# A change to a kernel

A Trainium2 kernel in Tile for eight cores. Each change is traced through the code before it is run; then its result is given, and at the end why.

## The inputs

From the reference program:

~~~python
kernel_name = 'mk_recurrent_d1_jaxref_r8_1aa4d4'
_drawn_inputs = setup_float32
def setup_float32(seed: int=0):
    np.random.seed(seed)
    _w = jnp.asarray
    def _L0_attn_setup():
        import jax, jax.numpy as jnp
        import numpy as np
        DIM = 128
        DIM_HEADS = 128
        HEADS = 8
        DHEAD = DIM_HEADS // HEADS
        EPS = 1e-06
        def _l2norm(t, axis=-1):
            n = jnp.sqrt(jnp.sum(t * t, axis=axis, keepdims=True))
            return t / jnp.maximum(n, 1e-12)
        key = jax.random.key(0)
        k1, k2, k3 = jax.random.split(key, 3)
        x = jax.random.normal(k1, (8, 512, DIM), dtype=jnp.float32)
        norm_weight = jnp.ones((DIM,), dtype=jnp.float32)
        w_qkv = jax.random.normal(k2, (3 * DIM_HEADS, DIM), dtype=jnp.float32) * (1.0 / np.sqrt(DIM))
        temperature = jnp.zeros((HEADS, 1, 1), dtype=jnp.float32)
        w_out = jax.random.normal(k3, (DIM, DIM_HEADS), dtype=jnp.float32) * (1.0 / np.sqrt(DIM_HEADS))
        return {'x': x, 'norm_weight': norm_weight, 'w_qkv': w_qkv, 'temperature': temperature, 'w_out': w_out}
    _L0_attn_in = _L0_attn_setup()
    def _L0_ffn_setup():
        import jax, jax.numpy as jnp
        import numpy as np
        B, S, D, E, F = (2, 256, 128, 8, 512)
        key = jax.random.key(0)
        ks = jax.random.split(key, 4)
        return {'hidden_states': jax.random.normal(ks[0], (B, S, D), dtype=jnp.float32), 'Wr': jax.random.normal(ks[1], (D, E), dtype=jnp.float32) * (1.0 / np.sqrt(D)), 'W1': jax.random.normal(ks[2], (E, D, F), dtype=jnp.float32) * (1.0 / np.sqrt(D)), 'b1': jnp.zeros((E, F), dtype=jnp.float32), 'W2': jax.random.normal(ks[3], (E, F, D), dtype=jnp.float32) * (1.0 / np.sqrt(F)), 'b2': jnp.zeros((E, D), dtype=jnp.float32)}
    _L0_ffn_in = _L0_ffn_setup()
    _d = {'L0_attn_x': _L0_attn_in['x'], 'L0_attn_norm_weight': _L0_attn_in['norm_weight'], 'L0_attn_w_qkv': _L0_attn_in['w_qkv'], 'L0_attn_temperature': _L0_attn_in['temperature'], 'L0_attn_w_out': _L0_attn_in['w_out'], 'L0_ffn_Wr': _L0_ffn_in['Wr'], 'L0_ffn_W1': _L0_ffn_in['W1'], 'L0_ffn_b1': _L0_ffn_in['b1'], 'L0_ffn_W2': _L0_ffn_in['W2'], 'L0_ffn_b2': _L0_ffn_in['b2']}
    _x0 = _d['L0_attn_x']
    _d['L0_attn_x'] = jax.random.normal(jax.random.fold_in(jax.random.key(0), 1), (2, 1024, 128), dtype=_x0.dtype)
    del _x0
    return _d
def setup_float32(seed=0):
    import zlib
    import numpy as np
    out = dict(_drawn_inputs(seed))
    spreads = {'L0_attn_norm_weight': (1.0, 0.6),
     'L0_attn_temperature': (0.0, 2.0),
     'L0_ffn_b1': (0.0, 0.8),
     'L0_ffn_b2': (0.0, 0.8)}
    factors = {}
    for name, (base, spread) in spreads.items():
        noise = np.random.default_rng([zlib.crc32(name.encode()), seed]).standard_normal(out[name].shape)
        drawn = base * np.exp(spread * noise) if base else spread * noise
        out[name] = jnp.asarray(drawn.astype(out[name].dtype))
    for name, factor in factors.items():
        out[name] = (out[name] * factor).astype(out[name].dtype)
    return out
def setup_inputs():
    return {k: jnp.asarray(v).astype(jnp.bfloat16) for k, v in setup_float32(0).items()}
~~~

## The kernel

This version passes the check below.

~~~python
from contextlib import ExitStack
from concourse import bass, mybir
from concourse.libnrt import get_dma_mask_from_physical, logical_to_physical_core_id, PhysicalAddress
F32 = mybir.dt.float32
F16 = mybir.dt.float16
BF = mybir.dt.bfloat16
I32 = mybir.dt.int32
ACT = mybir.ActivationFunctionType
ALU = mybir.AluOpType
AX = mybir.AxisListType
ENG = mybir.EngineType
NE, FF, D, C = 8, 512, 128, 64
NS = NE * C
def input_shard_spec():
    return {"L0_attn_x": ("core_a", ("core_b", "hbm"), None)}
def kernel(tc, ins, outs):
    nc = tc.nc
    x, out = ins["L0_attn_x"], outs[0]
    wr, w1, w2 = ins["L0_ffn_Wr"], ins["L0_ffn_W1"], ins["L0_ffn_W2"]
    b1, b2 = ins["L0_ffn_b1"], ins["L0_ffn_b2"]
    wqkv, wout = ins["L0_attn_w_qkv"], ins["L0_attn_w_out"]
    nw, temp = ins["L0_attn_norm_weight"], ins["L0_attn_temperature"]
    V, S, G, T = nc.vector, nc.scalar, nc.gpsimd, nc.tensor
    with (
        tc.sbuf_pool(name="wk", bufs=1) as wk,
        tc.psum_pool(name="ps", bufs=8) as psp,
        tc.manual_schedule(engines={ENG.PE, ENG.Activation, ENG.DVE, ENG.Pool, ENG.SP}),
    ):
        def mm(o, l, r, **k):
            k.setdefault("start", True)
            k.setdefault("stop", True)
            T.matmul(o, lhsT=l, rhs=r, **k)
        def psum(shape, dt, name):
            return psp.tile(shape, dt, name=name, tag="ps")
        def sb(shape, dt, name):
            return wk.tile(shape, dt, name=name)
        x_sb = sb([128, 2, D], BF, "x_sb")
        wr_sb = sb([128, NE], BF, "wr_sb")
        wq_sb = sb([128, 3, D], BF, "wq_sb")
        wo_sb = sb([64, 2, D], BF, "wo_sb")
        b1w = sb([16, FF], BF, "b1w")
        b2r = sb([NE, D], BF, "b2r")
        nw_sb = sb([128, 1], BF, "nw_sb")
        tp_sb = sb([128, 1], BF, "tp_sb")
        w1_sb = [sb([128, 2, FF], BF, f"w1_{k}") for k in range(4)]
        w2_sb = [sb([128, 2, 4, D], BF, f"w2_{k}") for k in range(4)]
        nc.sync.dma_start(out=x_sb[:], in_=x.rearrange("o (p j) d -> p (o j) d", j=2))
        nc.sync.dma_start(out=wr_sb[:], in_=wr[:, :])
        nc.sync.dma_start(out=wq_sb[:], in_=wqkv.rearrange("(p t) c -> p t c", t=3))
        b1v = b1[:, :]
        for k in range(4):
            nc.sync.dma_start(out=w1_sb[k][:], in_=w1[2 * k:2 * k + 2].rearrange("e d f -> d e f"))
            if k == 0:
                nc.sync.dma_start(out=b1w[:, 0:FF - 1], in_=bass.AP(tensor=b1v.tensor, offset=b1v.offset,
                                                                   ap=[[1, 2], [FF, NE], [1, FF - 1]]))
            if k == 1:
                tv = temp[:, :, 0]
                nc.sync.dma_start(out=tp_sb[:], in_=bass.AP(tensor=tv.tensor, offset=tv.offset, ap=[[1, 8], [0, 16], [1, 1]]))
        nc.sync.dma_start(out=wo_sb[:], in_=wout.rearrange("(p t) c -> p t c", t=2))
        nc.sync.dma_start(out=b2r[:], in_=b2[:, :])
        for k in range(2):
            nc.sync.dma_start(out=w2_sb[k][:], in_=w2[2 * k:2 * k + 2].rearrange("e (p c) d -> p e c d", c=4))
        NP = 34
        gall = sb([128, 8, NP], F32, "gall")
        every = sb([128, 8, 2 * D], BF, "every")
        ident = sb([128, 128], BF, "ident")
        ones = sb([128, 128], BF, "ones")
        nones = sb([128, 128], BF, "nones")
        cm = sb([128, 128], BF, "cm")
        tri = sb([128, 128], BF, "tri")
        eps = sb([128, 2], F32, "eps")
        ee = sb([128, 1], F32, "ee")
        ev = sb([128, 2], F32, "ev")
        ncap = sb([1, 1], F32, "ncap")
        G.dma_start(out=nw_sb[:], in_=nw.rearrange("(p o) -> p o", o=1))
        V.memset(ident[:], 1.0)
        V.memset(eps[:, 0:1], 1e-5)
        V.memset(eps[:, 1:2], 1e-11)
        V.memset(tri[:], -1.0)
        V.memset(cm[:], 1.0 / 128.0)
        V.memset(ones[:], 1.0)
        V.memset(nones[:], -1.0)
        V.memset(ee[:], 2.718281828459045)
        V.memset(ev[:], -0.5)
        V.memset(ncap[:], -float(C))
        V.memset(every[:, 1:8, :], 0.0)
        pid = V.partition_id()
        bsel = V.snap(pid - pid % 4).with_bounds(min_val=0, max_val=4)
        warm = sb([1, 2], F32, "warm")
        S.activation(warm[:, 0:1], eps[0:1, 0:1], ACT.Sqrt)
        G.affine_select(out=ident[:], in_=ident[:], compare_op=ALU.is_equal, fill=0.0, base=0,
                        pattern=[[-1, 128]], channel_multiplier=1)
        base = sb([1, 2, NE], BF, "base")
        G.iota(base[:], pattern=[[0, 2], [-256, NE]], base=2048, channel_multiplier=0, allow_small_or_imprecise_dtypes=True)
        G.affine_select(out=tri[:], in_=tri[:], compare_op=ALU.is_ge, fill=0.0, base=-1,
                        pattern=[[1, 128]], channel_multiplier=-1)
        ion = sb([128, NE, C], F16, "ion")
        G.iota(ion[:], pattern=[[-256, NE], [-1, C]], base=2048, channel_multiplier=0, allow_small_or_imprecise_dtypes=True)
        eb = sb([16, 2, 2, 4, C], BF, "eb")
        def fill_eb(fn, h):
            for q in range(2):
                i0 = 8 * q + 4 * h
                fn(eb[:, h, q], ident[0:16, i0:i0 + 4].rearrange("a (b o) -> a b o", o=1).broadcast_to([16, 4, C]))
        fill_eb(S.copy, 0)
        bl8 = sb([128, 8], BF, "bl8")
        G.memset(bl8[:], 1.0)
        G.affine_select(out=bl8[:], in_=bl8[:], compare_op=ALU.is_ge, fill=0.0, base=0,
                        pattern=[[-16, 8]], channel_multiplier=1)
        G.affine_select(out=bl8[:], in_=bl8[:], compare_op=ALU.is_ge, fill=0.0, base=15,
                        pattern=[[16, 8]], channel_multiplier=-1)
        first_exchange = ExitStack()
        cc = first_exchange.enter_context(tc.collective(replica_groups=[list(range(8))], shared_outs=[gall[:]], sems=1))
        nwf = sb([128, 1], F32, "nwf")
        G.tensor_copy(nwf[:], nw_sb[:])
        fill_eb(G.tensor_copy, 1)
        st = sb([128, 2, 6], F32, "st")
        mv = sb([128, 2, 2], F32, "mv")
        mean, var = mv[:, :, 0], mv[:, :, 1]
        pp = psum([128, 2, NE], F32, "p_p")
        pxT = psum([128, 256], BF, "p_xT")
        pw = psum([128, NE], F32, "p_w")
        for j in range(2):
            T.transpose(pxT[:, j * 128:(j + 1) * 128], x_sb[:, j, :], ident[:])
            V.bn_stats(st[:, j, :], x_sb[:, j, :])
        mm(pw[:], cm[:], wr_sb[:])
        mm(pp[:], ones[0:1, :], base[:], stop=False)
        xT = sb([128, 256], BF, "xT")
        S.copy(xT[:], pxT[:])
        wrc = sb([128, 2, NE], BF, "wrc")
        wrf = sb([128, NE], F32, "wrf")
        xc = sb([128, 2, D], BF, "xc")
        V.bn_aggr(mv[:, 0, :], st[:, 0, :])
        V.tensor_tensor(wrc[:, 0, :], wr_sb[:], pw[:], ALU.subtract)
        V.bn_aggr(mv[:, 1, :], st[:, 1, :])
        V.tensor_tensor(wrf[:], wr_sb[:], pw[:], ALU.subtract)
        V.tensor_scalar(xc[:, 0, :], x_sb[:, 0, :], mv[:, 0, 0:1], None, ALU.subtract)
        V.tensor_tensor(wrc[:, 1, :], wrf[:], wrc[:, 0, :], ALU.subtract)
        V.tensor_scalar(xc[:, 1, :], x_sb[:, 1, :], mv[:, 1, 0:1], None, ALU.subtract)
        pwT = psum([128, 3, D], BF, "p_wT")
        for t in range(3):
            T.transpose(pwT[:, t, :], wq_sb[:, t, :], ident[:])
        pl = psum([128, 2, NE], F32, "p_l")
        for j in range(2):
            for i in range(2):
                mm(pl[:, j, :], xT[:, j * 128:(j + 1) * 128], wrc[:, i, :], start=i == 0, stop=i == 1)
        pxc = psum([128, 256], BF, "p_xcT")
        for j in range(2):
            T.transpose(pxc[:, j * 128:(j + 1) * 128], xc[:, j, :], ident[:])
        sd = sb([128, 2, 2], F32, "sd")
        S.activation(sd[:, 0, :], var, ACT.Sqrt, bias=eps[:, 0:1])
        S.activation(sd[:, 1, :], var, ACT.Sqrt, bias=eps[:, 1:2], scale=1.0 + 1e-6)
        wT = sb([128, 3 * D], BF, "wT")
        wTv = wT[:].rearrange("c (p t) -> c t p", t=3)
        S.mul(wTv[:, :, 0:86], pwT[:, :, 0:86], nwf[:])
        xcT = sb([128, 256], BF, "xcT")
        S.copy(xcT[:], pxc[:])
        lc = sb([128, 2, NE], F32, "lc")
        S.copy(lc[:], pl[:])
        mx = sb([128, 2, 1], F32, "mx")
        V.reduce_max(mx[:, :, 0], pl[:], axis=AX.X)
        rs = sb([128, 2, 2], F32, "rs")
        V.reciprocal(rs[:], sd[:])
        mask = sb([128, 2, NE], BF, "mask")
        V.tensor_tensor(mask[:], pl[:], mx[:].broadcast_to([128, 2, NE]), ALU.is_equal)
        mm(pp[:], tri[:], mask[:], start=False, stop=False)
        mm(pp[:, 1, :], nones[:], mask[:, 0, :], start=False)
        pct = psum([1, NE], F32, "p_ct")
        for j in range(2):
            mm(pct[:], ones[:, 0:1], mask[:, j, :], start=j == 0, stop=j == 1)
        xn = sb([128, 2, D], BF, "xn")
        for j in range(2):
            V.tensor_scalar(xn[:, j, :], xc[:, j, :], rs[:, 0, j:j + 1], None, ALU.mult)
        over = sb([1, NE], F32, "over")
        flag = sb([1, 1], F32, "flag")
        S.activation(over[:], pct[:], ACT.Relu, bias=ncap[:], accum_out=flag[:])
        cd = sb([128, 2, NE], F32, "cd")
        code = sb([128, 2], F32, "code")
        for j in range(2):
            V.tensor_tensor_reduce(out=cd[:, j, :], in0=pp[:, j, :], in1=mask[:, j, :], scale=1.0, scalar=0.0,
                                   op0=ALU.mult, op1=ALU.max, accum_out=code[:, j:j + 1])
        def bank(ph, h, cp):
            mm(ph[:], b1w[:, 2 * cp:FF - 1:4], eb[:, h], stop=False)
        phs = {}
        pqk = [psum([128, 2 * D], F32, f"p_qk{j}") for j in range(2)]
        qk = sb([128, 2, 2, D], BF, "qk")
        for j in range(2):
            mm(pqk[j][:], xcT[:, j * 128:(j + 1) * 128], wT[:, 0:2 * D])
            S.mul(qk[:, j].rearrange("p t c -> p (t c)"), pqk[j][:], rs[:, 1, j:j + 1])
        phs[0, 0] = psum([128, 2, 256], F32, "ph00")
        bank(phs[0, 0], 0, 0)
        S.mul(wTv[:, :, 86:128], pwT[:, :, 86:128], nwf[:])
        S.activation(warm[:, 1:2], eps[0:1, 0:1], ACT.Gelu)
        oh = sb([128, 2, NS], BF, "oh")
        ionf = ion[:].rearrange("p e c -> p (e c)")
        def one_hot(h, j):
            s = slice(h * 256, h * 256 + 256)
            V.tensor_scalar(oh[:, j, s], ionf[:, s], code[:, j:j + 1], None, ALU.is_equal)
        sq = sb([128, 2, 2, D], BF, "sq")
        one_hot(0, 0)
        one_hot(0, 1)
        one_hot(1, 0)
        for j in range(2):
            V.tensor_mul(sq[:, j], qk[:, j], qk[:, j])
        one_hot(1, 1)
        own = sb([128, 2, 1], F32, "own")
        far = sb([128, 2, 16], F32, "far")
        onb = sb([128, 2, 16], F32, "onb")
        G.tensor_tensor(own[:, :, 0], bl8[:, 0:2], bl8[:, 2:4], ALU.add)
        G.tensor_tensor(own[:, :, 0], own[:, :, 0], bl8[:, 4:6], ALU.add)
        G.tensor_tensor(own[:, :, 0], own[:, :, 0], bl8[:, 6:8], ALU.add)
        G.tensor_scalar(far[:], own[:].broadcast_to([128, 2, 16]), 1e14, -1e14, ALU.mult, ALU.add)
        G.tensor_scalar(onb[:], own[:].broadcast_to([128, 2, 16]), -1e30, 1e30, ALU.mult, ALU.add)
        G.tensor_scalar(onb[:], onb[:], 1.0, None, ALU.max)
        ly = sb([128, 2, NE], F32, "ly")
        for j in range(2):
            G.tensor_scalar(ly[:, j, :], lc[:, j, :], mx[:, j, :], rs[:, 0, j:j + 1], ALU.subtract, ALU.mult)
        tpf = sb([128, 1], F32, "tpf")
        G.tensor_copy(tpf[:], tp_sb[:])
        et = sb([128, 1], F32, "et")
        G.tensor_tensor(et[:], ee[:], tpf[:], ALU.pow)
        def gather(ps, o_, h):
            for j in range(2):
                mm(ps[:], xn[:, j, :], o_[:, j, h * 256:(h + 1) * 256], start=j == 0, stop=j == 1)
        psel = [psum([128, 256], F32, f"p_sel{h}") for h in range(2)]
        gather(psel[0], oh, 0)
        pS = psum([128, 32], F32, "p_s")
        pN = psum([128, 2], F32, "p_n")
        for j in range(2):
            for g in range(4):
                s = slice(32 * g, 32 * g + 32)
                mm(pS[s, :], qk[:, j, 0, s], qk[:, j, 1, s], start=j == 0, stop=j == 1)
        for t in range(2):
            for j in range(2):
                mm(pN[:, t:t + 1], sq[:, j, t, :], ones[:, 0:1], start=j == 0, stop=j == 1)
        gather(psel[1], oh, 1)
        pay = sb([128, NP], F32, "pay")
        V.tensor_tensor(pay[:, 0:32], pS[:], far[:].rearrange("p b j -> p (b j)"), ALU.add)
        V.tensor_copy(pay[:, 32:34], pN[:])
        inc = cc.remote_dma_broadcast_einops(gall[:], pay[:], remote_sem=cc.sems[0], repeat="R p f -> S p R f")
        V.tensor_copy(w2_sb[2][0:1, 0, 0, 0:1], pay[0:1, 0:1])
        nc.sync.dma_start(out=w2_sb[2][:], in_=w2[4:6].rearrange("e (p c) d -> p e c d", c=4))
        for h in range(2):
            nc.sync.dma_start(out=w2_sb[3][:, h], in_=w2[6 + h].rearrange("(p c) d -> p c d", c=4))
        xs = sb([128, NS], BF, "xs")
        for h in range(2):
            V.tensor_copy(xs[:, h * 256:h * 256 + 256], psel[h][:])
        accd = sb([128, 2, D], BF, "accd")
        G.memset(accd[:], 0.0)
        cc.wait_inc(cc.sems[0], inc, acquire=[gall[:]])
        first_exchange.close()
        th = sb([128, 2, NE], F32, "th")
        S.activation(th[:], ly[:], ACT.Tanh, scale=0.5)
        ht = sb([128, 2, 4, 256], BF, "ht")
        def up(ph, ht_, xs_, h, cp):
            for q in range(2):
                c = 2 * cp + q
                for e in range(4 * h, 4 * h + 4):
                    s = slice((e - 4 * h) * C, (e - 4 * h) * C + C)
                    mm(ph[:, q, s], w1_sb[e // 2][:, e % 2, c::4], xs_[:, e * C:e * C + C], start=False,
                       stop=q == 1 and e % 4 == 3)
            S.activation(ht_[:, h, 2 * cp:2 * cp + 2, :], ph[:], ACT.Gelu)
        def transposed(po_, o_, q):
            for k in range(2):
                for j in range(2):
                    T.transpose(po_[:, k, j, :], o_[:, j, (2 * q + k) * 128:(2 * q + k + 1) * 128], ident[:])
        oht = sb([128, 4, 2, 128], BF, "oht")
        vT = sb([128, 256], BF, "vT")
        woT = sb([128, D], BF, "woT")
        poh = [psum([128, 2, 2, 128], BF, f"p_oh{q}") for q in range(2)]
        transposed(poh[0], oh, 0)
        V.tensor_copy(oht[:, 0:2], poh[0][:])
        up(phs[0, 0], ht, xs, 0, 0)
        phs[0, 1] = psum([128, 2, 256], F32, "ph01")
        bank(phs[0, 1], 0, 1)
        up(phs[0, 1], ht, xs, 0, 1)
        phs[1, 0] = psum([128, 2, 256], F32, "ph10")
        bank(phs[1, 0], 1, 0)
        up(phs[1, 0], ht, xs, 1, 0)
        phs[1, 1] = psum([128, 2, 256], F32, "ph11")
        bank(phs[1, 1], 1, 1)
        up(phs[1, 1], ht, xs, 1, 1)
        pv = psum([128, 256], F32, "p_v")
        mm(pv[:], wT[:, 2 * D:3 * D], xcT[:])
        pwo = psum([128, 2, 64], BF, "p_wo")
        for t in range(2):
            T.transpose(pwo[:, t, :], wo_sb[:, t, :], ident[0:64, 0:64])
        transposed(poh[1], oh, 1)
        dn = sb([128, 2, NE], F32, "dn")
        ex = sb([128, 2, NE], F32, "ex")
        pm = sb([128, 2], F32, "pm")
        cf = sb([128, 2], F32, "cf")
        V.tensor_scalar(dn[:], th[:], -1.0, 1.0, ALU.mult, ALU.add)
        V.reciprocal(dn[:], dn[:])
        V.scalar_tensor_tensor(ex[:], th[:], 1.0, dn[:], ALU.add, ALU.mult)
        V.reduce_sum(pm[:], ex[:], axis=AX.X)
        gs = sb([128, NP], F32, "gs")
        n2 = sb([128, 2], F32, "n2")
        rn = sb([128, 2], F32, "rn")
        V.reduce_sum(gs[:, 32:34], gall[:, bass.ds(bsel, 4), 32:34].rearrange("p r f -> p f r"), axis=AX.X)
        V.tensor_scalar(n2[:], gs[:, 32:34], 1e-24, None, ALU.max)
        G.tensor_tensor(rn[:], n2[:], ev[:], ALU.pow)
        V.reduce_sum(gs[:, 0:32], gall[:, bass.ds(bsel, 4), 0:32].rearrange("p r f -> p f r"), axis=AX.X)
        V.reciprocal(pm[:], pm[:])
        hp = sb([128, 2], F32, "hp")
        V.tensor_scalar(hp[:], pm[:], 0.5, None, ALU.mult)
        V.tensor_tensor(cf[:], hp[:], rs[:, 1, :], ALU.mult)
        V.tensor_copy(vT[:], pv[:])
        V.tensor_copy(woT[:].rearrange("c (p t) -> c t p", t=2), pwo[:])
        rk = sb([128, 32], F32, "rk")
        V.transpose(rk[:], rn[:, 1:2].broadcast_to([128, 32]))
        rq = sb([128, 1], F32, "rq")
        V.tensor_scalar(rq[:], rn[:, 0:1], et[:], 0.5, ALU.mult, ALU.mult)
        sim = sb([128, 32], F32, "sim")
        smx = sb([128, 2], F32, "smx")
        V.tensor_tensor_reduce(out=sim[:], in0=gs[:, 0:32], in1=rk[:], scale=rq[:], scalar=-3e38, op0=ALU.mult,
                               op1=ALU.max, accum_out=smx[:, 0:1])
        V.tensor_scalar(smx[:, 1:2], smx[:, 0:1], -1.0, None, ALU.mult)
        tt = sb([128, 32], F32, "tt")
        S.activation(tt[:], sim[:], ACT.Tanh, bias=smx[:, 1:2])
        V.tensor_copy(oht[:, 2:4], poh[1][:])
        dd = sb([128, 32], F32, "dd")
        V.scalar_tensor_tensor(dd[:], tt[:], -1.0, onb[:].rearrange("p b j -> p (b j)"), ALU.mult, ALU.add)
        V.reciprocal(dd[:], dd[:])
        ex2 = sb([128, 32], F32, "ex2")
        sm = sb([128, 1], F32, "sm")
        V.scalar_tensor_tensor(ex2[:], tt[:], 1.0, dd[:], ALU.add, ALU.mult, accum_out=sm[:])
        V.reciprocal(sm[:], sm[:])
        at = sb([128, 32], BF, "at")
        V.tensor_scalar(at[:], ex2[:], sm[:], None, ALU.mult)
        y = sb([128, 4, D], BF, "y")
        def down(po, ht_, k):
            mm(po[:], eb[0:8, k // 2, 0, (2 * k) % 4:(2 * k) % 4 + 2].rearrange("a b c -> a (b c)"), b2r[:], stop=False)
            for c in range(4):
                for h in range(2):
                    s = (2 * k + h) % 4 * C
                    mm(po[h * 64:h * 64 + 64, :], ht_[:, k // 2, c, s:s + C], w2_sb[k][:, h, c, :], start=False, stop=c == 3)
        po = []
        acc = []
        for k in range(4):
            po.append(psum([128, D], F32, f"po{k}"))
            down(po[k], ht, k)
            S.copy(y[:, k, :], po[k][:])
        acc = [psum([128, D], F32, f"acc{j}") for j in range(2)]
        for j in range(2):
            mm(acc[j][:], ident[:], accd[:, j, :], stop=False)
        for k in range(3):
            for j in range(2):
                mm(acc[j][:], oht[:, k, j, :], y[:, k, :], start=False, stop=False)
        p1 = psum([128, 128], F32, "p_t1")
        for g in range(4):
            s = slice(32 * g, 32 * g + 32)
            mm(p1[s, :], at[s, :], woT[s, :])
        t1 = sb([128, 128], BF, "t1")
        V.tensor_copy(t1[:], p1[:])
        for j in range(2):
            mm(acc[j][:], oht[:, 3, j, :], y[:, 3, :], start=False)
        p3 = [psum([128, D], F32, f"p_so{j}") for j in range(2)]
        for j in range(2):
            mm(p3[j][:], vT[:, j * 128:(j + 1) * 128], t1[:])
        tz = sb([128, 2, D], F32, "tz")
        g = sb([128, 2, D], F32, "g")
        o = sb([128, 2, D], BF, "o")
        for j in range(2):
            S.activation(tz[:, j, :], acc[j][:], ACT.Tanh, scale=hp[:, j:j + 1])
        for j in range(2):
            V.scalar_tensor_tensor(tz[:, j, :], tz[:, j, :], 1.0, acc[j][:], ALU.add, ALU.mult)
        for j in range(2):
            V.scalar_tensor_tensor(g[:, j, :], p3[j][:], cf[:, j:j + 1], tz[:, j, :], ALU.mult, ALU.mult)
        for j in range(2):
            V.tensor_add(o[:, j, :], g[:, j, :], x_sb[:, j, :])
        of = o[:].rearrange("p j d -> p (j d)")
        ov = out.rearrange("b t d -> (b t d)").rearrange("(r p f) -> p r f", r=8, p=128)
        nc.sync.dma_start(out=ov[:, 0, :], in_=of)
        with tc.collective(replica_groups=[list(range(8))], shared_outs=[every[:]], sems=2) as cc:
            for arm in tc.SwitchCoreId([ENG.Pool], n=128):
                lg = arm.logical
                first, r = lg - lg % 8, lg % 8
                def phys(q):
                    return logical_to_physical_core_id(first + q, arm.node_id_4, trn_type="TRN2")
                if r:
                    pa = PhysicalAddress.from_phys(phys(0), node_id=arm.node_id_4)
                    cc.remote_dma(every[:, r, :], of, remote_sem=cc.sems[r // 4], pid=pa.pnc, routing_id=pa.rid,
                                  dma_engine_mask=get_dma_mask_from_physical(phys(r), phys(0)))
                else:
                    cc.wait_entry_barrier(synchronizes=[every[:]])
                    for half in range(2):
                        n = sum(bin(get_dma_mask_from_physical(phys(q), phys(0))).count("1")
                                for q in range(max(1, half * 4), half * 4 + 4))
                        cc.wait_inc(cc.sems[half], n, acquire=[every[:, half * 4:half * 4 + 4, :]])
        nc.sync.dma_start(out=ov[:, 1:4, :], in_=every[:, 1:4, :])
        nc.sync.dma_start(out=ov[:, 4:8, :], in_=every[:, 4:8, :])
~~~

## The check

Each version is built for the chip and then run in the instruction-level simulator with its race detector on. The run must end, and the outputs must be finite and agree with the reference within bounds. A version can fail by a data race, a semaphore race, a deadlock, NaN or inf, wrong values, a read of memory that it has not written, or a refusal by the build. The simulator fills memory that was never written with NaN and refuses most reads of bytes that still belong to an earlier tile. Tile gives a tile its slot at its first write; tiles of one tag take their slots in the order in which the code first writes them, while other ready work may be reordered; a deadlock over slots is found when the kernel is built.

## Change 1, to the kernel above

~~~diff
--- before.py
+++ after.py
@@ -38,26 +38,26 @@
         wr_sb = sb([128, NE], BF, "wr_sb")
         wq_sb = sb([128, 3, D], BF, "wq_sb")
         wo_sb = sb([64, 2, D], BF, "wo_sb")
-        b1w = sb([16, FF], BF, "b1w")
-        b2r = sb([NE, D], BF, "b2r")
+        b1w = sb([128, FF], BF, "b1w")
+        b2r = sb([128, D], BF, "b2r")
         nw_sb = sb([128, 1], BF, "nw_sb")
         tp_sb = sb([128, 1], BF, "tp_sb")
         w1_sb = [sb([128, 2, FF], BF, f"w1_{k}") for k in range(4)]
         w2_sb = [sb([128, 2, 4, D], BF, f"w2_{k}") for k in range(4)]
+        G.dma_start(out=nw_sb[:], in_=nw.rearrange("(p o) -> p o", o=1))
+        G.memset(b2r[:], 0.0)
         nc.sync.dma_start(out=x_sb[:], in_=x.rearrange("o (p j) d -> p (o j) d", j=2))
         nc.sync.dma_start(out=wr_sb[:], in_=wr[:, :])
         nc.sync.dma_start(out=wq_sb[:], in_=wqkv.rearrange("(p t) c -> p t c", t=3))
-        b1v = b1[:, :]
         for k in range(4):
             nc.sync.dma_start(out=w1_sb[k][:], in_=w1[2 * k:2 * k + 2].rearrange("e d f -> d e f"))
-            if k == 0:
-                nc.sync.dma_start(out=b1w[:, 0:FF - 1], in_=bass.AP(tensor=b1v.tensor, offset=b1v.offset,
-                                                                   ap=[[1, 2], [FF, NE], [1, FF - 1]]))
+            if k < 2:
+                nc.sync.dma_start(out=b1w[32 * k:32 * k + 8, :], in_=b1[:, :])
             if k == 1:
                 tv = temp[:, :, 0]
                 nc.sync.dma_start(out=tp_sb[:], in_=bass.AP(tensor=tv.tensor, offset=tv.offset, ap=[[1, 8], [0, 16], [1, 1]]))
         nc.sync.dma_start(out=wo_sb[:], in_=wout.rearrange("(p t) c -> p t c", t=2))
-        nc.sync.dma_start(out=b2r[:], in_=b2[:, :])
+        nc.sync.dma_start(out=b2r[0:NE, :], in_=b2[:, :])
         for k in range(2):
             nc.sync.dma_start(out=w2_sb[k][:], in_=w2[2 * k:2 * k + 2].rearrange("e (p c) d -> p e c d", c=4))
         NP = 34
@@ -72,7 +72,6 @@
         ee = sb([128, 1], F32, "ee")
         ev = sb([128, 2], F32, "ev")
         ncap = sb([1, 1], F32, "ncap")
-        G.dma_start(out=nw_sb[:], in_=nw.rearrange("(p o) -> p o", o=1))
         V.memset(ident[:], 1.0)
         V.memset(eps[:, 0:1], 1e-5)
         V.memset(eps[:, 1:2], 1e-11)
@@ -96,23 +95,31 @@
                         pattern=[[1, 128]], channel_multiplier=-1)
         ion = sb([128, NE, C], F16, "ion")
         G.iota(ion[:], pattern=[[-256, NE], [-1, C]], base=2048, channel_multiplier=0, allow_small_or_imprecise_dtypes=True)
-        eb = sb([16, 2, 2, 4, C], BF, "eb")
-        def fill_eb(fn, h):
-            for q in range(2):
-                i0 = 8 * q + 4 * h
-                fn(eb[:, h, q], ident[0:16, i0:i0 + 4].rearrange("a (b o) -> a b o", o=1).broadcast_to([16, 4, C]))
-        fill_eb(S.copy, 0)
+        eb8 = sb([128, 8, 1], F32, "eb8")
+        eb = sb([128, 8, C], BF, "eb")
+        V.reduce_sum(eb8[:, :, 0], ident[:].rearrange("p (g r) -> p r g", g=4)[:, 0:8, :], axis=AX.X)
+        S.copy(eb[:], eb8[:].broadcast_to([128, 8, C]))
+        nwf = sb([128, 1], F32, "nwf")
+        G.tensor_copy(nwf[:], nw_sb[:])
+        for c in range(2, 4):
+            G.dma_start(out=b1w[32 * c:32 * c + 8, :], in_=b1[:, :])
         bl8 = sb([128, 8], BF, "bl8")
         G.memset(bl8[:], 1.0)
         G.affine_select(out=bl8[:], in_=bl8[:], compare_op=ALU.is_ge, fill=0.0, base=0,
                         pattern=[[-16, 8]], channel_multiplier=1)
         G.affine_select(out=bl8[:], in_=bl8[:], compare_op=ALU.is_ge, fill=0.0, base=15,
                         pattern=[[16, 8]], channel_multiplier=-1)
+        own = sb([128, 2, 1], F32, "own")
+        far = sb([128, 2, 16], F32, "far")
+        onb = sb([128, 2, 16], F32, "onb")
+        G.tensor_tensor(own[:, :, 0], bl8[:, 0:2], bl8[:, 2:4], ALU.add)
+        G.tensor_tensor(own[:, :, 0], own[:, :, 0], bl8[:, 4:6], ALU.add)
+        G.tensor_tensor(own[:, :, 0], own[:, :, 0], bl8[:, 6:8], ALU.add)
+        G.tensor_scalar(far[:], own[:].broadcast_to([128, 2, 16]), 1e14, -1e14, ALU.mult, ALU.add)
+        G.tensor_scalar(onb[:], own[:].broadcast_to([128, 2, 16]), -1e30, 1e30, ALU.mult, ALU.add)
+        G.tensor_scalar(onb[:], onb[:], 1.0, None, ALU.max)
         first_exchange = ExitStack()
         cc = first_exchange.enter_context(tc.collective(replica_groups=[list(range(8))], shared_outs=[gall[:]], sems=1))
-        nwf = sb([128, 1], F32, "nwf")
-        G.tensor_copy(nwf[:], nw_sb[:])
-        fill_eb(G.tensor_copy, 1)
         st = sb([128, 2, 6], F32, "st")
         mv = sb([128, 2, 2], F32, "mv")
         mean, var = mv[:, :, 0], mv[:, :, 1]
@@ -154,14 +161,15 @@
         S.mul(wTv[:, :, 0:86], pwT[:, :, 0:86], nwf[:])
         xcT = sb([128, 256], BF, "xcT")
         S.copy(xcT[:], pxc[:])
-        lc = sb([128, 2, NE], F32, "lc")
-        S.copy(lc[:], pl[:])
         mx = sb([128, 2, 1], F32, "mx")
         V.reduce_max(mx[:, :, 0], pl[:], axis=AX.X)
         rs = sb([128, 2, 2], F32, "rs")
         V.reciprocal(rs[:], sd[:])
         mask = sb([128, 2, NE], BF, "mask")
         V.tensor_tensor(mask[:], pl[:], mx[:].broadcast_to([128, 2, NE]), ALU.is_equal)
+        lc = sb([128, 2, NE], F32, "lc")
+        S.copy(lc[:], pl[:])
+        S.mul(wTv[:, :, 86:128], pwT[:, :, 86:128], nwf[:])
         mm(pp[:], tri[:], mask[:], start=False, stop=False)
         mm(pp[:, 1, :], nones[:], mask[:, 0, :], start=False)
         pct = psum([1, NE], F32, "p_ct")
@@ -178,17 +186,24 @@
         for j in range(2):
             V.tensor_tensor_reduce(out=cd[:, j, :], in0=pp[:, j, :], in1=mask[:, j, :], scale=1.0, scalar=0.0,
                                    op0=ALU.mult, op1=ALU.max, accum_out=code[:, j:j + 1])
-        def bank(ph, h, cp):
-            mm(ph[:], b1w[:, 2 * cp:FF - 1:4], eb[:, h], stop=False)
         phs = {}
         pqk = [psum([128, 2 * D], F32, f"p_qk{j}") for j in range(2)]
         qk = sb([128, 2, 2, D], BF, "qk")
         for j in range(2):
             mm(pqk[j][:], xcT[:, j * 128:(j + 1) * 128], wT[:, 0:2 * D])
             S.mul(qk[:, j].rearrange("p t c -> p (t c)"), pqk[j][:], rs[:, 1, j:j + 1])
-        phs[0, 0] = psum([128, 2, 256], F32, "ph00")
-        bank(phs[0, 0], 0, 0)
-        S.mul(wTv[:, :, 86:128], pwT[:, :, 86:128], nwf[:])
+        def banks(phs):
+            for q in range(2):
+                for g in range(4):
+                    h, cp = g // 2, g % 2
+                    r = slice(32 * g, 32 * g + 8)
+                    mm(phs[h, cp][:, q, :], b1w[r, 2 * cp + q::4], eb[r, 4 * h:4 * h + 4, :], start=q == 0, stop=False)
+        pv = psum([128, 256], F32, "p_v")
+        mm(pv[:], wT[:, 2 * D:3 * D], xcT[:])
+        for h in range(2):
+            for cp in range(2):
+                phs[h, cp] = psum([128, 2, 256], F32, f"ph{h}{cp}")
+        banks(phs)
         S.activation(warm[:, 1:2], eps[0:1, 0:1], ACT.Gelu)
         oh = sb([128, 2, NS], BF, "oh")
         ionf = ion[:].rearrange("p e c -> p (e c)")
@@ -196,21 +211,14 @@
             s = slice(h * 256, h * 256 + 256)
             V.tensor_scalar(oh[:, j, s], ionf[:, s], code[:, j:j + 1], None, ALU.is_equal)
         sq = sb([128, 2, 2, D], BF, "sq")
+        vT = sb([128, 256], BF, "vT")
         one_hot(0, 0)
         one_hot(0, 1)
+        V.tensor_mul(sq[:, 0], qk[:, 0], qk[:, 0])
         one_hot(1, 0)
-        for j in range(2):
-            V.tensor_mul(sq[:, j], qk[:, j], qk[:, j])
+        V.tensor_mul(sq[:, 1], qk[:, 1], qk[:, 1])
         one_hot(1, 1)
-        own = sb([128, 2, 1], F32, "own")
-        far = sb([128, 2, 16], F32, "far")
-        onb = sb([128, 2, 16], F32, "onb")
-        G.tensor_tensor(own[:, :, 0], bl8[:, 0:2], bl8[:, 2:4], ALU.add)
-        G.tensor_tensor(own[:, :, 0], own[:, :, 0], bl8[:, 4:6], ALU.add)
-        G.tensor_tensor(own[:, :, 0], own[:, :, 0], bl8[:, 6:8], ALU.add)
-        G.tensor_scalar(far[:], own[:].broadcast_to([128, 2, 16]), 1e14, -1e14, ALU.mult, ALU.add)
-        G.tensor_scalar(onb[:], own[:].broadcast_to([128, 2, 16]), -1e30, 1e30, ALU.mult, ALU.add)
-        G.tensor_scalar(onb[:], onb[:], 1.0, None, ALU.max)
+        V.tensor_copy(vT[:], pv[:])
         ly = sb([128, 2, NE], F32, "ly")
         for j in range(2):
             G.tensor_scalar(ly[:, j, :], lc[:, j, :], mx[:, j, :], rs[:, 0, j:j + 1], ALU.subtract, ALU.mult)
@@ -264,26 +272,17 @@
                 for j in range(2):
                     T.transpose(po_[:, k, j, :], o_[:, j, (2 * q + k) * 128:(2 * q + k + 1) * 128], ident[:])
         oht = sb([128, 4, 2, 128], BF, "oht")
-        vT = sb([128, 256], BF, "vT")
         woT = sb([128, D], BF, "woT")
         poh = [psum([128, 2, 2, 128], BF, f"p_oh{q}") for q in range(2)]
         transposed(poh[0], oh, 0)
         V.tensor_copy(oht[:, 0:2], poh[0][:])
-        up(phs[0, 0], ht, xs, 0, 0)
-        phs[0, 1] = psum([128, 2, 256], F32, "ph01")
-        bank(phs[0, 1], 0, 1)
-        up(phs[0, 1], ht, xs, 0, 1)
-        phs[1, 0] = psum([128, 2, 256], F32, "ph10")
-        bank(phs[1, 0], 1, 0)
-        up(phs[1, 0], ht, xs, 1, 0)
-        phs[1, 1] = psum([128, 2, 256], F32, "ph11")
-        bank(phs[1, 1], 1, 1)
-        up(phs[1, 1], ht, xs, 1, 1)
-        pv = psum([128, 256], F32, "p_v")
-        mm(pv[:], wT[:, 2 * D:3 * D], xcT[:])
         pwo = psum([128, 2, 64], BF, "p_wo")
         for t in range(2):
             T.transpose(pwo[:, t, :], wo_sb[:, t, :], ident[0:64, 0:64])
+        V.tensor_copy(woT[:].rearrange("c (p t) -> c t p", t=2), pwo[:])
+        for h in range(2):
+            for cp in range(2):
+                up(phs[h, cp], ht, xs, h, cp)
         transposed(poh[1], oh, 1)
         dn = sb([128, 2, NE], F32, "dn")
         ex = sb([128, 2, NE], F32, "ex")
@@ -304,8 +303,6 @@
         hp = sb([128, 2], F32, "hp")
         V.tensor_scalar(hp[:], pm[:], 0.5, None, ALU.mult)
         V.tensor_tensor(cf[:], hp[:], rs[:, 1, :], ALU.mult)
-        V.tensor_copy(vT[:], pv[:])
-        V.tensor_copy(woT[:].rearrange("c (p t) -> c t p", t=2), pwo[:])
         rk = sb([128, 32], F32, "rk")
         V.transpose(rk[:], rn[:, 1:2].broadcast_to([128, 32]))
         rq = sb([128, 1], F32, "rq")
@@ -329,11 +326,13 @@
         V.tensor_scalar(at[:], ex2[:], sm[:], None, ALU.mult)
         y = sb([128, 4, D], BF, "y")
         def down(po, ht_, k):
-            mm(po[:], eb[0:8, k // 2, 0, (2 * k) % 4:(2 * k) % 4 + 2].rearrange("a b c -> a (b c)"), b2r[:], stop=False)
-            for c in range(4):
+            for c in range(-1, 4):
                 for h in range(2):
                     s = (2 * k + h) % 4 * C
-                    mm(po[h * 64:h * 64 + 64, :], ht_[:, k // 2, c, s:s + C], w2_sb[k][:, h, c, :], start=False, stop=c == 3)
+                    if c < 0:
+                        mm(po[h * 64:h * 64 + 64, :], eb[:, 2 * k + h, :], b2r[:], stop=False)
+                    else:
+                        mm(po[h * 64:h * 64 + 64, :], ht_[:, k // 2, c, s:s + C], w2_sb[k][:, h, c, :], start=False, stop=c == 3)
         po = []
         acc = []
         for k in range(4):
@@ -358,14 +357,16 @@
         for j in range(2):
             mm(p3[j][:], vT[:, j * 128:(j + 1) * 128], t1[:])
         tz = sb([128, 2, D], F32, "tz")
-        g = sb([128, 2, D], F32, "g")
+        az = sb([128, 2, D], F32, "az")
+        g = sb([128, 2, D], BF, "g")
         o = sb([128, 2, D], BF, "o")
         for j in range(2):
             S.activation(tz[:, j, :], acc[j][:], ACT.Tanh, scale=hp[:, j:j + 1])
-        for j in range(2):
-            V.scalar_tensor_tensor(tz[:, j, :], tz[:, j, :], 1.0, acc[j][:], ALU.add, ALU.mult)
-        for j in range(2):
-            V.scalar_tensor_tensor(g[:, j, :], p3[j][:], cf[:, j:j + 1], tz[:, j, :], ALU.mult, ALU.mult)
+            S.mul(az[:, j, :], acc[j][:], cf[:, j:j + 1])
+        for j in range(2):
+            V.scalar_tensor_tensor(tz[:, j, :], tz[:, j, :], 1.0, az[:, j, :], ALU.add, ALU.mult)
+        for j in range(2):
+            V.tensor_tensor(g[:, j, :], p3[j][:], tz[:, j, :], ALU.mult)
         for j in range(2):
             V.tensor_add(o[:, j, :], g[:, j, :], x_sb[:, j, :])
         of = o[:].rearrange("p j d -> p (j d)")
~~~

### Trace

1. Hunks in order.
- Loads: `b1w` becomes [128, FF] and `b2r` becomes [128, D]. The `nw_sb` DMA moves to the front. `G.memset(b2r[:], 0.0)` is new. b1 is loaded whole at partitions 0 and 32 on SP, and b2 goes to rows 0:8.
- Constants: `eb` changes from [16,2,2,4,C] to [128,8,C], built from a new `eb8`. `nwf` moves up, Pool loads b1 at partitions 64 and 96, and `own/far/onb` move before the collective.
- `lc` and the second `wTv` mul move after `mask`.
- `banks` replaces `bank`. All four `ph` tiles (tag ps) and `pv` are first written before the gathers.
- The `vT` copy moves up, and `sq` is interleaved with the one-hots.
- `pwo` and the `woT` copy move before `up`, and the four `up` calls run together.
- `down`: the bias is added by two 64-row matmuls per k.
- Tail: new `az`; `g` becomes BF.

2. Contents of `eb`. `ident` viewed as `"p (g r) -> p r g"` with g=4 gives r in 0..31, cut to 0:8. The sum over g is 1 exactly when p = 32g + r. Row 0 gives r=0, row 33 gives r=1, row 103 gives r=7, and row 8 gives all zeros. The sum is F32, so no low-precision reduction occurs. `S.copy(eb[:], eb8[:].broadcast_to([128, 8, C]))` writes all 128 rows. Row 32g+e therefore holds ones at expert e's 64 columns. The new V `reduce_sum` waits for Pool's `affine_select` on `ident`, which needs only V's earlier memset, so no cycle forms there.

3. Up-projection bias. For g=0, h=0, cp=0, q=0, the operands are `b1w[0:8, 0::4]` (128 columns) and `eb[0:8, 0:4, :]` (256 columns). For g=2, h=1, cp=0, q=1 they are `b1w[64:72, 1::4]` and `eb[64:72, 4:8, :]`. For g=3, q=1 they are `b1w[96:104, 3::4]`, columns 3..511, again 128. The column of b1 is 2cp+q+4m, which matches `c = 2 * cp + q` and `c::4` in `up`. The old form read b1 shifted by q at the same columns, so the values agree.

4. Are all read rows of `b1w` written? Rows 0:8 and 32:40 come from SP when k < 2. Rows 64:72 and 96:104 come from Pool with c = 2, 3. Rows 8:32 and the other gaps stay unwritten, but each matmul reads eight rows only. No unwritten byte is read. Both DMA sides are BF, so there is no cast.

5. Written-bits in the `ph` banks. A tile [128,2,256] F32 is 2048 bytes, one bank. The q=0 matmul has start=True and clears the bits of the bank over all four quadrants, though it writes columns 0..255 only. The q=1 matmul has start=False. Does it add to stale data? The Trainium skill's PSUM page says the clear covers the whole 2 KiB bank, and that a matmul without `first_mm` overwrites where the bit is clear. Columns 256..511 are thus overwritten with the bias. Later `up` matmuls add to set bits. No second start touches those banks.

6. Row tiles. K=8 at partitions 0, 32, 64 and 96 puts each g in its own row tile. The hazard is two row tiles of one tiling mode writing one bank and quadrant at once. With h = g // 2 and cp = g % 2, g=0..3 map to ph00, ph01, ph10 and ph11: four tiles and four banks. The q=1 round returns to the same row tile for each bank. Full-height writes to these banks come only in `up`, after `xs`, whose V copies wait for the later `psel` matmuls; the tensor engine page has matmuls completing in program order. Start partition 96 is an allowed tile position.

7. PSUM slots, eight, taken at first write: pxT, pw, pp, pwT, pl, pxc, pct, pqk0. Then pqk1, pv and ph00, ph01, ph10, ph11. At ph11 the possible holders are pp, pct, pqk0, pqk1, pv and three ph, which fill all eight. Can one be released without later PE work? pct goes with ACT's `over`, pp with V's code reductions, and pqk with ACT's `S.mul`. None needs a later matmul. pwT is read last by the moved `S.mul`, before `over`. That mul waits behind `lc`, which only needs `pl` and at most V's mask.

8. Next come psel0, pS, pN and psel1. With four ph held, these fill eight once pqk0/1, pp, pct and pv are gone. pv leaves with `V.tensor_copy(vT[:], pv[:])`, which follows `sq`, and `sq` needs only `qk` from ACT. poh0 needs a ninth tile: pS leaves after the `pay` add on V, which needs matmuls already issued. pwo takes pN's slot or one freed by the `xs` copies. These V operations precede `V.tensor_copy(oht[:, 0:2], poh[0][:])`. A strict modulo rotation would hand poh0 the slot of ph00 and deadlock, but slots come from a free pool, so any released bank serves.

9. Then poh1, po0..po3, acc0/1, p1 and p3. The four ph banks leave at their Gelus, pwo at the `woT` copy, and poh1 at V's later copy. That copy is not waiting for any `down`. Each po is read by ACT, and that read needs no later matmul. The supply suffices.

10. `pv` reads `wT[:, 256:384]`. Flat index is 3p+t, so p < 86 covers up to 257, and the rest comes from the `86:128` mul, now issued earlier on ACT. The writer precedes in code, so the dependency is tracked. `vT` and `woT` keep one writer each, ahead of p3 and p1.

11. `down` bias. `eb[:, 2 * k + h, :]` is [128,64], with ones at rows e, 32+e, 64+e and 96+e. Would b2 be counted four times? `G.memset(b2r[:], 0.0)` leaves rows 8..127 zero and the DMA then writes 0:8, with the write-after-write tracked. Only row e contributes. For k=3, h=1 the expert is 7. The start for h=0 clears quadrants 0 and 1, and for h=1 quadrants 2 and 3, so neither erases the other. The c=0..3 matmuls follow with start=False.

12. Pool moves. `far` and `onb` depend on `bl8` only, which is complete. `nwf` waits on the `nw_sb` DMA, issued earlier. The two b1 DMAs follow and wait for nothing cyclic. The exchange semaphores are untouched.

13. Tail. `az = acc*cf`, then `tz = (tanh+1)*az`, then `g = p3*tz`. The product is the former one. V reads one PSUM input, `p3`, and acc is now read by ACT alone. BF `g` adds one rounding of relative size about 2^-9 before a BF output, which is small. The `az` growth of 2 KiB is partly offset by `eb` halving.

14. No fault emerges. The riskiest new access is the start=False write to the second half of each `ph` bank, closed by the whole-bank clear from `start=q == 0`. Next is four long-held ph banks, closed by V's release of pS at the `pay` add. The forecast is a pass, with residual doubt on slot allocation.

Verdict before the run: it passes the check (chance of passing: 84 in 100).

### Result

The version passed the check.

## Why change 1 passed

A near version read memory that it had not written, or went out of bounds:

~~~text
concourse.bass_interp.WorkerFailure: Worker process crashed during simulation: 1 (exit code 1), 2 (exit code 1), 3 (exit code 1), 4 (exit code 1), 5 (exit code 1), 6 (exit code 1), 7 (exit code 1), 8 (exit code 1)
Worker 1 raised ValueError: b1w_106: access pattern [[16384, 4], [1, 4096]] at element offset 0, with 2-byte elements, spans bytes [0, 8192) of each partition, counted from the tensor's first byte there, but the tensor's bytes there are [0, 1024). On trn2 a run past the end does not wrap into the next partition: it lands on whatever is allocated after the tensor in the same one. Keep the access inside the tensor, or allocate one tensor that covers the whole range
[cut]
~~~

From that version to this one (the hunks that bear on the fault; 4 others are left out):

~~~diff
--- before.py
+++ after.py
@@ -45,13 +45,13 @@
         w1_sb = [sb([128, 2, FF], BF, f"w1_{k}") for k in range(4)]
         w2_sb = [sb([128, 2, 4, D], BF, f"w2_{k}") for k in range(4)]
+        G.dma_start(out=nw_sb[:], in_=nw.rearrange("(p o) -> p o", o=1))
+        G.memset(b2r[:], 0.0)
         nc.sync.dma_start(out=x_sb[:], in_=x.rearrange("o (p j) d -> p (o j) d", j=2))
         nc.sync.dma_start(out=wr_sb[:], in_=wr[:, :])
         nc.sync.dma_start(out=wq_sb[:], in_=wqkv.rearrange("(p t) c -> p t c", t=3))
-        b1v = b1[:, :]
         for k in range(4):
             nc.sync.dma_start(out=w1_sb[k][:], in_=w1[2 * k:2 * k + 2].rearrange("e d f -> d e f"))
-            if k == 0:
-                nc.sync.dma_start(out=b1w[:].rearrange("(c r) f -> c r f", c=4)[:, 0:8, :],
-                                  in_=bass.AP(tensor=b1v.tensor, offset=b1v.offset, ap=[[0, 4], [FF, NE], [1, FF]]))
+            if k < 2:
+                nc.sync.dma_start(out=b1w[32 * k:32 * k + 8, :], in_=b1[:, :])
             if k == 1:
                 tv = temp[:, :, 0]
@@ -101,5 +100,8 @@
         V.reduce_sum(eb8[:, :, 0], ident[:].rearrange("p (g r) -> p r g", g=4)[:, 0:8, :], axis=AX.X)
         S.copy(eb[:], eb8[:].broadcast_to([128, 8, C]))
-        G.memset(b2r[:], 0.0)
+        nwf = sb([128, 1], F32, "nwf")
+        G.tensor_copy(nwf[:], nw_sb[:])
+        for c in range(2, 4):
+            G.dma_start(out=b1w[32 * c:32 * c + 8, :], in_=b1[:, :])
         bl8 = sb([128, 8], BF, "bl8")
         G.memset(bl8[:], 1.0)
~~~

The b1 rows could most easily have broken. `banks` reads `b1w[r, 2 * cp + q::4]` on eight rows starting at 0, 32, 64 and 96, so four row groups need a copy. Four separate DMAs make them: `b1w[32 * k:32 * k + 8, :]` on SP for k = 0, 1 and `b1w[32 * c:32 * c + 8, :]` on Pool for c = 2, 3. In each, the eight partitions are dim 0 and 512 elements (1024 bytes) run along each.

The near version used one DMA into `b1w[:].rearrange("(c r) f -> c r f", c=4)[:, 0:8, :]`. Its dim 0 stepped 32 rows (32 × 512 = 16384), and r and f merged into `[1, 4096]`. The message reads that as 8192 bytes in each of four partitions whose rows hold 1024, and refuses it. The rule is in the message and on the skill's SBUF and DMA pages: the partition comes from dim 0 alone, and a later dim runs on inside the same partition.

The row tiles hold too, since bank g gets only row tile g in `banks`. The written-bits hold because `start=q == 0` clears the whole 2 KiB bank before the q = 1 half overwrites. The b2 bias counts once because `G.memset(b2r[:], 0.0)` zeroes rows 8 to 127.

On a chip. No chip run of this version is shown, and a pass in the simulator leaves that open.

The trace in hindsight. The forecast was right. Steps 4 to 6 decided it; step 4 found a writer for all four row groups but did not test how the DMA destination addresses partitions, which is where the near version failed. Step 6 is false in "Full-height writes to these banks come only in `up`": the `banks` matmuls have 128 stationary columns and also write all 128 partitions; what is confined to `up` is the contraction over all 128 rows. Step 13 is false in "The `az` growth of 2 KiB is partly offset": `az` is 2 × 128 × 4 = 1024 bytes per partition, and `eb` falls from 2048 to 1024, offsetting it in full. The pass settles the slot question left open in step 14: no build deadlock with four `ph` banks held.

To carry over. When one load must fill several row groups of an SBUF tile, check that the DMA's partitions come from dim 0 alone; a sliced `(c r) f -> c r f` view walks past the row, while one DMA per group stays inside it.
